# Moving the four query and key projections of the attention pass from plain fp32 matmuls to split float32r products, with added setup splits, a GpSimd low part and a small Vector reordering

A Trainium2 kernel in raw Bass, reviewed for correctness before it was run.

## The reference

~~~python
import numpy as np
import jax
import jax.numpy as jnp
def _softmax(x, axis=-1):
    return jax.nn.softmax(x, axis=axis)
def _gelu(x):
    return jax.nn.gelu(x, approximate=True)
def _silu(x):
    return jax.nn.silu(x)
def _sigmoid(x):
    return jax.nn.sigmoid(x)
def _layernorm(x, axis=-1, eps=1e-05):
    m = jnp.mean(x, axis=axis, keepdims=True)
    v = jnp.var(x, axis=axis, keepdims=True)
    return (x - m) / jnp.sqrt(v + eps)
def _scatter_add(tgt, idx, src, axis=0):
    return tgt.at[idx].add(src)
def _segment_sum(src, seg, n):
    return jax.ops.segment_sum(src, seg, n)
kernel_name = 'mk_seq_postln_d1_jaxref_r8_c05897'
def setup_inputs(seed: int=0):
    np.random.seed(seed)
    _w = jnp.asarray
    def _L0_attn_setup():
        import jax, jax.numpy as jnp
        import numpy as np
        ROPE_THETA = 10000.0
        N_HEAD = 16
        def _rope(x, theta):
            T, D = (x.shape[-2], x.shape[-1])
            pos = jnp.arange(T, dtype=jnp.float32)
            inv_freq = 1.0 / theta ** (jnp.arange(0, D, 2, dtype=jnp.float32) / D)
            freqs = pos[:, None] * inv_freq[None, :]
            cos = jnp.cos(freqs).astype(x.dtype)[None, None]
            sin = jnp.sin(freqs).astype(x.dtype)[None, None]
            x_even = x[..., ::2]
            x_odd = x[..., 1::2]
            rot = jnp.stack((x_even * cos - x_odd * sin, x_even * sin + x_odd * cos), axis=-1)
            return rot.reshape(x.shape)
        key = jax.random.key(seed)
        ks = jax.random.split(key, 5)
        B, T, E = (4, 256, 128)
        s = 0.02
        return {'x': jax.random.normal(ks[0], (B, T, E), jnp.float32), 'Wqkv': jax.random.normal(ks[1], (E, 3 * E), jnp.float32) * s, 'bqkv': jax.random.normal(ks[2], (3 * E,), jnp.float32) * s, 'Wproj': jax.random.normal(ks[3], (E, E), jnp.float32) * s, 'bproj': jax.random.normal(ks[4], (E,), jnp.float32) * s}
    _L0_attn_in = _L0_attn_setup()
    def _L0_ffn_setup():
        import jax, jax.numpy as jnp
        import numpy as np
        from jax import lax
        DIM = 128
        N_EXPERTS = 16
        TOPK = 4
        N_GROUPS = 4
        TOPK_GROUPS = 2
        ROUTE_SCALE = 1.0
        INTER = 64
        SHARED_INTER = 2 * INTER
        def _gate(x, gate_w):
            T = x.shape[0]
            logits = x @ gate_w.T
            scores = jax.nn.softmax(logits.astype(jnp.float32), axis=-1)
            original_scores = scores
            g = scores.reshape(T, N_GROUPS, N_EXPERTS // N_GROUPS)
            group_scores = g.max(axis=-1)
            _, gidx = lax.top_k(group_scores, TOPK_GROUPS)
            gmask = jnp.zeros_like(group_scores).at[jnp.arange(T)[:, None], gidx].set(1.0)
            masked = (g * gmask[..., None]).reshape(T, N_EXPERTS)
            _, indices = lax.top_k(masked, TOPK)
            weights = jnp.take_along_axis(original_scores, indices, axis=1)
            weights = weights * ROUTE_SCALE
            return (weights.astype(x.dtype), indices)
        key = jax.random.key(seed)
        ks = jax.random.split(key, 8)
        s = lambda fan_in: 1.0 / np.sqrt(fan_in)
        return {'x': jax.random.normal(ks[0], (2, 128, DIM), dtype=jnp.float32), 'gate_w': jax.random.normal(ks[1], (N_EXPERTS, DIM), dtype=jnp.float32) * s(DIM), 'w1': jax.random.normal(ks[2], (N_EXPERTS, DIM, INTER), dtype=jnp.float32) * s(DIM), 'w2': jax.random.normal(ks[3], (N_EXPERTS, INTER, DIM), dtype=jnp.float32) * s(INTER), 'w3': jax.random.normal(ks[4], (N_EXPERTS, DIM, INTER), dtype=jnp.float32) * s(DIM), 'ws1': jax.random.normal(ks[5], (DIM, SHARED_INTER), dtype=jnp.float32) * s(DIM), 'ws2': jax.random.normal(ks[6], (SHARED_INTER, DIM), dtype=jnp.float32) * s(SHARED_INTER), 'ws3': jax.random.normal(ks[7], (DIM, SHARED_INTER), dtype=jnp.float32) * s(DIM)}
    _L0_ffn_in = _L0_ffn_setup()
    _d = {'L0_attn_x': _L0_attn_in['x'], 'L0_attn_Wqkv': _L0_attn_in['Wqkv'], 'L0_attn_bqkv': _L0_attn_in['bqkv'], 'L0_attn_Wproj': _L0_attn_in['Wproj'], 'L0_attn_bproj': _L0_attn_in['bproj'], 'L0_ffn_gate_w': _L0_ffn_in['gate_w'], 'L0_ffn_w1': _L0_ffn_in['w1'], 'L0_ffn_w2': _L0_ffn_in['w2'], 'L0_ffn_w3': _L0_ffn_in['w3'], 'L0_ffn_ws1': _L0_ffn_in['ws1'], 'L0_ffn_ws2': _L0_ffn_in['ws2'], 'L0_ffn_ws3': _L0_ffn_in['ws3']}
    _x0 = _d['L0_attn_x']
    _d['L0_attn_x'] = jax.random.normal(jax.random.fold_in(jax.random.key(seed), 1), (16, 512, 128), dtype=_x0.dtype)
    del _x0
    return _d
def reference(L0_attn_x, L0_attn_Wqkv, L0_attn_bqkv, L0_attn_Wproj, L0_attn_bproj, L0_ffn_gate_w, L0_ffn_w1, L0_ffn_w2, L0_ffn_w3, L0_ffn_ws1, L0_ffn_ws2, L0_ffn_ws3):
    def _L0_attn_ref(x, Wqkv, bqkv, Wproj, bproj):
        import jax, jax.numpy as jnp
        import numpy as np
        ROPE_THETA = 10000.0
        N_HEAD = 16
        def _rope(x, theta):
            T, D = (x.shape[-2], x.shape[-1])
            pos = jnp.arange(T, dtype=jnp.float32)
            inv_freq = 1.0 / theta ** (jnp.arange(0, D, 2, dtype=jnp.float32) / D)
            freqs = pos[:, None] * inv_freq[None, :]
            cos = jnp.cos(freqs).astype(x.dtype)[None, None]
            sin = jnp.sin(freqs).astype(x.dtype)[None, None]
            x_even = x[..., ::2]
            x_odd = x[..., 1::2]
            rot = jnp.stack((x_even * cos - x_odd * sin, x_even * sin + x_odd * cos), axis=-1)
            return rot.reshape(x.shape)
        B, T, E = x.shape
        H = N_HEAD
        D = E // H
        qkv = x @ Wqkv + bqkv
        q, k, v = jnp.split(qkv, 3, axis=-1)
        q = q.reshape(B, T, H, D).transpose(0, 2, 1, 3)
        k = k.reshape(B, T, H, D).transpose(0, 2, 1, 3)
        v = v.reshape(B, T, H, D).transpose(0, 2, 1, 3)
        q = _rope(q, ROPE_THETA)
        k = _rope(k, ROPE_THETA)
        scores = jnp.einsum('bhqd,bhkd->bhqk', q, k) * D ** (-0.5)
        causal = jnp.tril(jnp.ones((T, T), dtype=bool))
        scores = jnp.where(causal[None, None], scores, -jnp.inf)
        weights = jax.nn.softmax(scores, axis=-1)
        out = jnp.einsum('bhqk,bhkd->bhqd', weights, v)
        out = out.transpose(0, 2, 1, 3).reshape(B, T, E)
        return out @ Wproj + bproj
    def _L0_ffn_ref(x, gate_w, w1, w2, w3, ws1, ws2, ws3):
        import jax, jax.numpy as jnp
        import numpy as np
        from jax import lax
        DIM = 128
        N_EXPERTS = 16
        TOPK = 4
        N_GROUPS = 4
        TOPK_GROUPS = 2
        ROUTE_SCALE = 1.0
        INTER = 64
        SHARED_INTER = 2 * INTER
        def _gate(x, gate_w):
            T = x.shape[0]
            logits = x @ gate_w.T
            scores = jax.nn.softmax(logits.astype(jnp.float32), axis=-1)
            original_scores = scores
            g = scores.reshape(T, N_GROUPS, N_EXPERTS // N_GROUPS)
            group_scores = g.max(axis=-1)
            _, gidx = lax.top_k(group_scores, TOPK_GROUPS)
            gmask = jnp.zeros_like(group_scores).at[jnp.arange(T)[:, None], gidx].set(1.0)
            masked = (g * gmask[..., None]).reshape(T, N_EXPERTS)
            _, indices = lax.top_k(masked, TOPK)
            weights = jnp.take_along_axis(original_scores, indices, axis=1)
            weights = weights * ROUTE_SCALE
            return (weights.astype(x.dtype), indices)
        shape = x.shape
        xt = x.reshape(-1, DIM)
        T = xt.shape[0]
        weights, indices = _gate(xt, gate_w)
        c = jnp.zeros((T, N_EXPERTS), dtype=xt.dtype)
        c = c.at[jnp.arange(T)[:, None], indices].add(weights)
        h1 = jnp.einsum('td,edi->tei', xt, w1)
        h3 = jnp.einsum('td,edi->tei', xt, w3)
        a = jax.nn.silu(h1) * h3
        y = jnp.einsum('tei,eid,te->td', a, w2, c)
        z = jax.nn.silu(xt @ ws1) * (xt @ ws3) @ ws2
        return (y + z).reshape(shape)
    x = L0_attn_x
    x = _layernorm(x + _L0_attn_ref(x, L0_attn_Wqkv, L0_attn_bqkv, L0_attn_Wproj, L0_attn_bproj), axis=-1)
    x = _layernorm(x + _L0_ffn_ref(x, L0_ffn_gate_w, L0_ffn_w1, L0_ffn_w2, L0_ffn_w3, L0_ffn_ws1, L0_ffn_ws2, L0_ffn_ws3), axis=-1)
    return x
_drawn_inputs = setup_inputs
def setup_inputs(seed=0):
    import zlib
    import numpy as np
    out = dict(_drawn_inputs(seed))
    spreads = {}
    factors = {'L0_attn_Wqkv': 6.045, 'L0_attn_bqkv': 6.404, 'L0_attn_Wproj': 4.819}
    for name, (base, spread) in spreads.items():
        noise = np.random.default_rng([zlib.crc32(name.encode()), seed]).standard_normal(out[name].shape)
        drawn = base * np.exp(spread * noise) if base else spread * noise
        out[name] = jnp.asarray(drawn.astype(out[name].dtype))
    for name, factor in factors.items():
        out[name] = (out[name] * factor).astype(out[name].dtype)
    return out
~~~

## The kernel before

This version passed the check below.

Parts that the change does not touch are left out, as marked.

~~~python
from contextlib import ExitStack
import numpy as np
import concourse.bass as bass
from concourse import mybir
ALU = mybir.AluOpType
ACT = mybir.ActivationFunctionType
F32 = mybir.dt.float32
F32R = mybir.dt.float32r
BF16 = mybir.dt.bfloat16
I32 = mybir.dt.int32
AX_X = mybir.AxisListType.X
P = 128
B, T, E = 16, 512, 128
H, D = 16, 8
G, HG = 4, 4
TT = T // P
SPLIT = 3
NPROD = SPLIT * SPLIT
KROWS = NPROD * D
KA = 96
MROW = 96
NEXP, INTER = 16, 64
NCH = NEXP * INTER // P
NGRP, EPG = 4, 4
TOP_GROUPS, TOP_EXPERTS = 2, 4
SCALE = float(D) ** -0.5
EPS = 1e-5
MASKED = -3.0e38
BF16_ONES = float(np.uint32(0x3F803F80).view(np.float32))
SETUP_DVE = 17
SETUP_BIAS = 11
A_UNITS = 11
B_UNITS = 5
A_SPLIT = [(0, 2), (2, 4), (4, 6), (6, 8), (8, 11)]
C_ID, C_COS, C_SIN, C_MASK = 0, P, P + T, P + 2 * T
C_SEL = C_MASK + P
C_L16 = C_SEL + NCH * P
C_L4 = C_L16 + NEXP * NEXP
C_END = C_L4 + NGRP * NGRP
# ... lines 40 to 56 left out
ITEMS = [("xt", 2), ("m1", 0), ("q", 2), ("qr", 2), ("ta3", -1), ("k", 2), ("m2", 0), ("kr", 2), ("tb", -1),
         ("ta0", 0), ("tc", -1), ("m3", 0), ("v", 2), ("ta1", 0), ("m0", 1), ("td", -1), ("te", -1), ("ta2", 0)]
AT = {(0, 0): "xt", (0, 1): "m1", (0, 2): "q", (0, 3): "qr", (0, 4): "ta3", (1, 0): "k", (1, 1): "m2",
      (1, 2): "kr", (1, 3): "tb", (1, 4): "ta0", (2, 0): "tc", (2, 1): "m3", (2, 2): "v", (2, 4): "ta1",
      (3, 1): "m0", (3, 2): "td", (3, 3): "te", (3, 4): "ta2"}
SHIFT = dict(ITEMS)
ORDER = [n for n, _ in ITEMS]
LOOP = range(3, B - 3)
def exists(b, shift):
    return not isinstance(b, int) or 0 <= b + shift < B
def item_no(b, name):
    if isinstance(b, int):
        before = sum(exists(s, sh) for s in range(-2, b) for _, sh in ITEMS)
# ... lines 70 to 76 left out
ROUTER_START, ROUTER_GROUPS, ROUTER_EXPERTS = 4, 5, 8
class Chain:
    def __init__(self, engine, semaphore):
        self.engine, self.semaphore, self.base, self.n = engine, semaphore, 0, 0
    def __call__(self, instruction):
        instruction.then_inc(self.semaphore, 1)
        self.n += 1
    def wait(self, alone=False):
        if isinstance(self.base, int) and self.base + self.n == 0:
            return
# ... lines 87 to 106 left out
def layer_kernel(nc, x, wqkv, bqkv, wproj, bproj, gate_w, w1, w2, w3, ws1, ws2, ws3, consts, out):
    with ExitStack() as ctx:
        def sb(name, shape, dt=F32):
            return ctx.enter_context(nc.sbuf_tensor(name, shape, dt))
        def dram(name, shape, dt):
            return nc.dram_tensor(name, shape, dt, kind="Internal").ap()
# ... lines 113 to 115 left out
            "w3h": sb("w3h", [P, (NCH + 1) * P], F32R), "w3l": sb("w3l", [P, (NCH + 1) * P], F32R),
            "w2h": sb("w2h", [P, (NCH + 1) * P], F32R), "w2l": sb("w2l", [P, (NCH + 1) * P], F32R),
            "selb": sb("selb", [SPLIT * NEXP, NCH, P], BF16), "identb": sb("identb", [P, P], BF16),
            "less": sb("less", [P, C_END - C_L16]),
            "x1t_d": dram("x1t_d", [B, P, T], F32),
            "e_d": dram("e_d", [B, P, TT * NEXP], F32),
        }
        attention_pass(nc, w, x, wqkv, bqkv, wproj, bproj, gate_w, w1, w2, w3, ws1, ws2, ws3, consts)
        expert_pass(nc, w, out)
def norm_seed(nc, chain, mv, small, done):
    y, t, var, half = (small[:, n, :] for n in range(4))
    chain(nc.vector.tensor_scalar(var, mv[:, :, 1], EPS, None, ALU.add))
    chain.wait()
    chain(nc.vector.tensor_scalar(t.bitcast(I32), var.bitcast(I32), 1, None, ALU.logical_shift_right))
    chain(nc.vector.tensor_scalar(half, var, -0.5, None, ALU.mult))
    chain.wait()
    nc.vector.tensor_scalar(y.bitcast(I32), t.bitcast(I32), -1.0, float(0x5F3759DF), ALU.mult, ALU.add).then_inc(done, 1)
def norm_newton(nc, chain, small):
    y, t, half = (small[:, n, :] for n in (0, 1, 3))
    chain(nc.gpsimd.tensor_tensor(t, y, y, ALU.mult))
    chain.wait()
    chain(nc.gpsimd.tensor_tensor(t, t, half, ALU.mult))
    chain.wait(alone=True)
    chain(nc.gpsimd.tensor_scalar(t, t, 1.5, None, ALU.add))
    chain.wait()
    chain(nc.gpsimd.tensor_tensor(y, y, t, ALU.mult))
    chain.wait()
NEWTON = 3
def attention_pass(nc, w, x, wqkv, bqkv, wproj, bproj, gate_w, w1, w2, w3, ws1, ws2, ws3, consts):
    ctx = ExitStack()
    with ctx:
        def sb(name, shape, dt=F32):
            return ctx.enter_context(nc.sbuf_tensor(name, shape, dt))
        def sem(name):
            return ctx.enter_context(nc.semaphore(name))
        identf, identb = w["identf"], w["identb"]
        wraw = sb("wraw", [P, 3 * E])
        wrope = sb("wrope", [P, 4, P])
        brow = sb("brow", [1, 3 * E])
        brope = sb("brope", [1, 4, P])
        bprow = sb("bprow", [1, E])
        ones = sb("ones", [1, P])
        bcol = sb("bcol", [P, 4])
        bv = sb("bv", [P, E])
        bp = sb("bp", [P, E])
        wp = sb("wp", [P, E])
        gwrow = sb("gwrow", [NEXP, E])
        gwt = sb("gwt", [P, NEXP])
        cos = sb("cos", [P, T])
        sin = sb("sin", [P, T])
        maskf = sb("maskf", [P, P])
        maskb = sb("maskb", [P, P], BF16)
        self_ = sb("self_", [SPLIT * NEXP, NCH * P])
        wraw1 = sb("wraw1", [P, (NCH + 1) * P])
        wraw3 = sb("wraw3", [P, (NCH + 1) * P])
        wraw2 = sb("wraw2", [P, (NCH + 1) * P])
        EXPERT_WEIGHTS = ((wraw1, w["w1h"], w["w1l"]), (wraw3, w["w3h"], w["w3l"]), (wraw2, w["w2h"], w["w2l"]))
        x_in = sb("x_in", [P, TT, E])
        xt = sb("xt", [P, T])
        rope_cos = sb("rope_cos", [P, 2, T])
        rope_sin = sb("rope_sin", [P, 2, T])
        roped = sb("roped", [P, 2, T])
        rest = sb("rest", [P, 2, T])
        parts = sb("parts", [P, 2, SPLIT, T], BF16)
        qs = sb("qs", [P, G, HG * T], BF16)
        ks = sb("ks", [P, G, HG * T], BF16)
        vfresh = sb("vfresh", [P, TT, E])
        vstage = sb("vstage", [P, TT, E])
        v = sb("v", [P, G, TT, HG, 32])
# ... lines 185 to 204 left out
        bounce = nc.dram_tensor("bounce", [B, 2, NPROD, P, T], BF16, kind="Internal").ap()
        psA = [ctx.enter_context(nc.psum_tensor(f"psA{i}", [P, T], F32)) for i in range(2)]
        psB = [ctx.enter_context(nc.psum_tensor(f"psB{i}", [P, 2 * T], F32)) for i in range(2)]
        psO = ctx.enter_context(nc.psum_tensor("psO", [P, T], F32))
        psM = ctx.enter_context(nc.psum_tensor("psM", [P, T], F32))
# ... lines 210 to 225 left out
        a_reduced = sem("a_reduced")
        negm_ready = sem("negm_ready")
        b_scored = sem("b_scored")
        exp_done = sem("exp_done")
        causal_done = sem("causal_done")
        pv_done = sem("pv_done")
        ot_copied = sem("ot_copied")
        v_moved = sem("v_moved")
        v_copied = sem("v_copied")
        roped_ready = sem("roped_ready")
        part0_ready = sem("part0_ready")
        rest_ready = sem("rest_ready")
        part1_ready = sem("part1_ready")
        item_full = sem("item_full")
        item_free = sem("item_free")
        xb_ready = sem("xb_ready")
        x1_ready = sem("x1_ready")
        ez_ready = sem("ez_ready")
        x1t_stored = sem("x1t_stored")
# ... lines 245 to 251 left out
        def _(sp):
            for dst, src in (
                (wraw[:, :], wqkv), (brow[:, :], bqkv.rearrange("(a n) -> a n", a=1)), (identf[:, :], consts[:, C_ID:C_ID + P]),
            ):
                sp.dma_start(dst, src).then_inc(wqkv_in, 16)
            sp.dma_start(x_in[:, :, :], xv[0]).then_inc(x_in_loaded, 16)
            for dst, src in (
# ... lines 259 to 261 left out
            ):
                sp.dma_start(dst, src).then_inc(consts_in, 16)
            for dst, src in (
                (wp[:, :], wproj), (self_[:, :], consts[0:SPLIT * NEXP, C_SEL:C_L16]),
# ... lines 266 to 271 left out
            ):
                sp.dma_start(dst, src).then_inc(weights_in, 16)
            def load_group(b, g):
                wait_alone(sp, bounced, 96 * (b + 1))
                if exists(b, -1):
                    wait_alone(sp, b_scored, 20 * b - 20 + 5 * g + 5)
                for side, dst in ((0, qs), (1, ks)):
                    sp.dma_start(dst[0:KROWS, g, :],
                                 bounce[b, side][:, 32 * g:32 * g + 32, :].rearrange("a (d h) t -> a d (h t)", h=HG)
                                 ).then_inc(qk_loaded[g], 16)
            def load_mrows(b, g, body, item):
                wait_alone(sp, item_free, item_no(body, item))
                sp.dma_start(qs[MROW:MROW + SPLIT, g, :], mrows[:, :]).then_inc(mrows_loaded[g], 16)
            def bounce_parts(b, side):
# ... lines 286 to 289 left out
            def step(b):
# ... lines 291 to 301 left out
                if exists(b, 3):
                    wait_alone(sp, item_full, item_no(b, "xt"))
                    sp.dma_start(x_in[:, :, :], xv[b + 3]).then_inc(x_in_loaded, 16)
                if exists(b, 2):
# ... lines 306 to 315 left out
                if exists(b, -1):
                    wait_alone(sp, item_free, item_no(b, "td"))
                    sp.dma_start(w["x1t_d"][b - 1], x1t[:, :]).then_inc(x1t_stored, 16)
                    wait_alone(sp, ez_ready, b)
# ... lines 320 to 324 left out
        def _(pool):
            nc.gpsimd.memset(ks[:, :, :].bitcast(F32), 0.0).then_inc(setup_pool, 1)
            pool.wait_ge(setup_pool, 1)
            nc.gpsimd.memset(ks[MROW:MROW + SPLIT, :, :].bitcast(F32), BF16_ONES).then_inc(setup_pool, 1)
            pool.wait_ge(setup_pool, 2)
            def split(part, b, side):
                n = 2 * (b + 2) + side
                if part == 0:
                    pool.wait_ge(item_free, item_no(b, ("qr", "kr")[side]))
                    nc.gpsimd.tensor_tensor(roped[:, side, :], rope_cos[:, side, :], rope_sin[:, side, :],
                                            ALU.add).then_inc(roped_ready, 1)
                elif part == 1:
                    pool.wait_ge(part0_ready, n + 1)
                    nc.gpsimd.tensor_tensor(rest[:, side, :], roped[:, side, :], parts[:, side, 0, :],
                                            ALU.subtract).then_inc(rest_ready, 1)
                else:
                    pool.wait_ge(part1_ready, n + 1)
                    nc.gpsimd.tensor_tensor(parts[:, side, 2, :], rest[:, side, :], parts[:, side, 1, :],
                                            ALU.subtract).then_inc(parts_ready, 1)
            chain = Chain(pool, pool_own)
            chain.per = 4 * NEWTON
# ... lines 346 to 348 left out
            def step(b):
                for t in range(G):
                    for u in range(B_UNITS):
                        if exists(b, 0):
                            wait_alone(pool, exp_done, 20 * b + 5 * t + u + 1)
                            unit = probs[:, t % 2, u, :]
                            if u < HG:
                                causal(unit.rearrange("p (a n) -> p a n", n=T)[:, :, 0:P], 2)
                                causal(unit[:, T + 384:2 * T].rearrange("p (a n) -> p a n", a=1), 1).then_inc(causal_done, 1)
                            else:
                                causal(unit.rearrange("p (a n) -> p a n", a=HG)[:, :, 0:P], HG).then_inc(causal_done, 1)
                        if isinstance(b, int) and b == -1 and t == 0 and u < len(EXPERT_WEIGHTS):
                            raw, high, low = EXPERT_WEIGHTS[u]
                            pool.wait_ge(weights_rounded, u + 1)
                            nc.gpsimd.tensor_tensor(low[:, :], raw[:, :], high[:, :].bitcast(F32),
                                                    ALU.subtract).then_inc(weights_low, 1)
                        for side, first in ((0, 4), (1, 9)):
                            if exists(b, 2) and 5 * t + u - first in (0, 2, 4):
                                split((5 * t + u - first) // 2, b, side)
                        if (t, u) == (2, 4) and exists(b, -1):
                            pool.wait_ge(seed_ready, b)
                            for _ in range(NEWTON):
                                norm_newton(nc, chain, small)
                        if (t, u) == (1, 1) and exists(b, -1):
                            pool.wait_ge(xres_loaded, 16 * b)
                            if exists(b, -2):
                                pool.wait_ge(item_free, item_no(b - 1, "tc"))
                            nc.gpsimd.tensor_tensor(xb[:, :, :], xres[:, :, :],
                                                    bp[:, :].rearrange("p (a n) -> p a n", a=1).broadcast_to([P, TT, E]),
                                                    ALU.add).then_inc(xb_ready, 1)
            pool.wait_ge(setup_dve, SETUP_DVE)
            run_steps(pool, step, chain)
        @block.scalar
        def _(act):
            def round_part(part, b, side):
                n = 2 * (b + 2) + side
                if part == 0:
                    act.wait_ge(roped_ready, n + 1)
                    if exists(b, 1):
                        act.wait_ge(bounced, 96 * (b + 2))
                    nc.scalar.copy(parts[:, side, 0, :], roped[:, side, :]).then_inc(part0_ready, 1)
                else:
                    act.wait_ge(rest_ready, n + 1)
                    nc.scalar.copy(parts[:, side, 1, :], rest[:, side, :]).then_inc(part1_ready, 1)
            def copy_v(b, g):
                act.wait_ge(v_moved, b + 1)
# ... lines 395 to 399 left out
            def step(b):
                for t in range(G):
                    for u in range(B_UNITS):
# ... lines 403 to 411 left out
                        if isinstance(b, int) and b == -1 and t == 0 and u < len(EXPERT_WEIGHTS):
                            act.wait_ge(weights_in, 16 * 9)
                            raw, high, _ = EXPERT_WEIGHTS[u]
                            nc.scalar.copy(high[:, :], raw[:, :]).then_inc(weights_rounded, 1)
                            if u == 0:
                                nc.scalar.copy(w["selb"][:, :, :].rearrange("p c n -> p (c n)"),
                                               self_[:, :]).then_inc(selb_ready, 1)
                        if u == 3 and exists(b, 0 if t else -1):
                            act.wait_ge(pv_done, 4 * b + t)
                            before = (b, ("ta3", "ta0", "ta1")[t - 1]) if t else (b - 1, "ta2")
                            if exists(before[0], SHIFT[before[1]]):
                                act.wait_ge(item_full, item_no(*before))
                            nc.scalar.copy(ot[:, :], psO[:, :]).then_inc(ot_copied, 1)
                        if (t, u) == (3, 4) and exists(b, -1):
                            act.wait_ge(item_free, item_no(b, "te"))
                            if exists(b, -2):
                                act.wait_ge(ez_stored, 16 * (b - 1))
                            nc.scalar.activation(ez[:, :], z[:, :, :].rearrange("p t e -> p (t e)"), ACT.Exp).then_inc(ez_ready, 1)
                        item = AT.get((t, u))
                        if item in ("tb", "xt", "td") and exists(b, SHIFT[item]):
                            act.wait_ge(item_full, item_no(b, item))
                            if item == "td" and exists(b, -2):
                                act.wait_ge(x1t_stored, 16 * (b - 1))
                            dst = {"tb": ot2, "xt": xt, "td": x1t}[item]
                            nc.scalar.copy(dst[:, :], psM[:, :]).then_inc(item_free, 1)
                        for side, first in ((0, 5), (1, 10)):
                            if exists(b, 2) and 5 * t + u - first in (0, 2):
                                round_part((5 * t + u - first) // 2, b, side)
                        for at, ahead, g in (((0, 1), 0, 2), ((1, 0), 0, 3), ((2, 1), 1, 0), ((3, 1), 1, 1)):
                            if (t, u) == at and exists(b, ahead):
                                copy_v(b + ahead, g)
                        if (t, u) == (1, 1) and exists(b, 1):
                            act.wait_ge(item_free, item_no(b - 1, "v"))
                            if exists(b, 0):
                                act.wait_ge(v_copied, 4 * b + 4)
                            nc.scalar.copy(vstage[:, :, :], vfresh[:, :, :]).then_inc(v_moved, 1)
            act.wait_ge(setup_dve, 3)
            run_steps(act, step)
        @block.tensor
        def _(pe):
            pe.wait_ge(setup_dve, SETUP_BIAS)
            pe.wait_ge(consts_in, 16 * 5)
            for i in range(4):
                nc.tensor.matmul(psM[:, i:i + 1], brope[0:1, i, :], ones[0:1, 0:1], start=True, stop=True)
            nc.tensor.matmul(psM[:, 8:8 + E], ones[0:1, :], brow[0:1, 2 * E:3 * E], start=True, stop=True)
            nc.tensor.matmul(psM[:, 136:136 + E], ones[0:1, :], bprow[0:1, :], start=True, stop=True)
            nc.tensor.transpose(psM[:, 264:264 + NEXP], gwrow[:, :], identf[0:NEXP, 0:NEXP]).then_inc(setup_pe, 1)
            pe.wait_ge(setup_dve, SETUP_DVE)
            pe.wait_ge(setup_pool, 2)
            def item(b, name):
                no = item_no(b, name)
                if not (isinstance(no, int) and no == 1):
                    wait_alone(pe, item_free, no - 1)
                if name in ("m0", "m1", "m2", "m3"):
                    g = int(name[1])
# ... lines 467 to 469 left out
                elif name == "xt":
                    pe.wait_ge(x_in_loaded, 16 * (b + 3))
                    for t in range(TT):
                        last = nc.tensor.transpose(psM[:, P * t:P * t + P], x_in[:, t, :], identf[:, :])
                elif name == "v":
                    for t in range(TT):
                        last = nc.tensor.matmul(psM[:, P * t:P * t + P], xt[:, P * t:P * t + P], wraw[:, 2 * E:3 * E],
                                                start=True, stop=True)
                elif name in ("q", "qr", "k", "kr"):
                    last = nc.tensor.matmul(psM[:, :], wrope[:, ("q", "qr", "k", "kr").index(name), :], xt[:, :],
                                            start=True, stop=True)
                elif name[:2] == "ta":
                    g = int(name[2])
                    pe.wait_ge(ot_copied, 4 * (b + SHIFT[name]) + g + 1)
                    for t in range(TT):
                        last = nc.tensor.transpose(psM[:, P * t:P * t + P], ot[:, P * t:P * t + P], identf[:, :])
                elif name == "tb":
                    for t in range(TT):
                        last = nc.tensor.transpose(psM[:, P * t:P * t + P], o[:, t, :], identf[:, :])
                elif name == "tc":
# ... lines 490 to 501 left out
                last.then_inc(item_full, 1)
            def score_a(b, g, unit):
                if unit < 8:
                    qt, heads = (3, [unit]) if unit < 4 else (2, [unit - 4])
# ... lines 506 to 573 left out
        def _(dve):
            chain = Chain(dve, dve_own)
            chain.per = 4 * 3 + 4 + 1 + 2 * TT + 3
            nc.vector.memset(qs[:, :, :].bitcast(F32), 0.0).then_inc(setup_dve, 1)
            nc.vector.memset(v[:, :, :, :, :], 0.0).then_inc(setup_dve, 1)
            dve.wait_ge(setup_dve, 2)
            nc.vector.memset(v[:, :, :, :, D:D + 1], 1.0).then_inc(setup_dve, 1)
            dve.wait_ge(wqkv_in, 16 * 3)
            nc.vector.tensor_copy(identb[:, :], identf[:, :]).then_inc(setup_dve, 1)
            nc.vector.memset(ones[:, :], 1.0).then_inc(setup_dve, 1)
            def spread(dst, src):
                plain = dst[:, 0, :].rearrange("p (g d h) -> p g h d", g=G, d=D)
                turned = dst[:, 1, :].rearrange("p (g d two h) -> p g h d two", g=G, d=D // 2, two=2)
# ... lines 587 to 589 left out
                nc.vector.tensor_scalar(turned[:, :, :, :, 0], pairs[:, :, :, :, 1], -1.0, None, ALU.mult)
                last = nc.vector.tensor_copy(turned[:, :, :, :, 1], pairs[:, :, :, :, 0])
                last.then_inc(setup_dve, 1)
            for side in range(2):
                spread(wrope[:, 2 * side:2 * side + 2, :], wraw[:, E * side:E * side + E])
                spread(brope[:, 2 * side:2 * side + 2, :], brow[:, E * side:E * side + E])
            dve.wait_ge(consts_in, 16 * 5)
            nc.vector.tensor_copy(maskb[:, :], maskf[:, :]).then_inc(setup_dve, 1)
            nc.vector.memset(st[:, :, :], 0.0).then_inc(setup_dve, 1)
            dve.wait_ge(setup_pe, 1)
            nc.vector.tensor_copy(bcol[:, :], psM[:, 0:4]).then_inc(setup_dve, 1)
            nc.vector.tensor_copy(bv[:, :], psM[:, 8:8 + E]).then_inc(setup_dve, 1)
            nc.vector.tensor_copy(bp[:, :], psM[:, 136:136 + E]).then_inc(setup_dve, 1)
            nc.vector.tensor_copy(gwt[:, :], psM[:, 264:264 + NEXP]).then_inc(setup_dve, 1)
            nc.vector.memset(small[:, :, :], 0.0).then_inc(setup_dve, 1)
            nc.vector.memset(mv[:, :, :], 0.0).then_inc(setup_dve, 1)
            dve.wait_ge(setup_dve, SETUP_DVE)
            def reduce_a(b, g, unit):
                dve.wait_ge(a_scored, 44 * b + 11 * g + unit + 1)
                bank = psA[(11 * g + unit) % 2]
                if unit < 8:
# ... lines 611 to 617 left out
            def split_max(b, g):
# ... lines 619 to 626 left out
                chain.wait()
                nc.vector.tensor_tensor(negm[:, 2, :], mrest[:, 0, :], negm[:, 1, :], ALU.subtract).then_inc(negm_ready, 1)
            def item(b, name):
                dve.wait_ge(item_full, item_no(b, name))
                if name in ("m0", "m1", "m2", "m3"):
                    g = int(name[1])
                    if g:
                        dve.wait_ge(mrows_loaded[g - 1], 16 * (b + 1))
                    elif exists(b, 0):
                        dve.wait_ge(mrows_loaded[3], 16 * (b + 1))
                    nc.vector.tensor_copy(mrows[:, :], psM[:, :].bitcast(BF16)[0:SPLIT * HG * TT, 0:P]).then_inc(item_free, 1)
                elif name == "v":
                    if exists(b, 1):
                        dve.wait_ge(v_moved, b + 2)
                    nc.vector.tensor_tensor(vfresh[:, :, :], psM[:, :].rearrange("p (t e) -> p t e", t=TT),
                                            bv[:, :].rearrange("p (a n) -> p a n", a=1).broadcast_to([P, TT, E]),
                                            ALU.add).then_inc(item_free, 1)
                elif name in ("q", "qr", "k", "kr"):
                    side, turned = name[0] == "k", len(name) == 2
# ... lines 646 to 648 left out
                    nc.vector.scalar_tensor_tensor(out=dst[:, int(side), :], in0=psM[:, :],
                                                   scalar=bcol[:, 2 * side + turned:2 * side + turned + 1],
                                                   in1=table[:, :], op0=ALU.add, op1=ALU.mult).then_inc(item_free, 1)
                elif name[:2] == "ta":
                    g = int(name[2])
# ... lines 654 to 656 left out
                    nc.vector.tensor_tensor(o[:, :, 32 * g:32 * g + 32].rearrange("p t (h d) -> p t h d", h=HG),
                                            got[:, :, :, 0:D],
                                            rden[:, :, :].rearrange("p t (h a) -> p t h a", a=1).broadcast_to([P, TT, HG, D]),
                                            ALU.mult).then_inc(item_free, 1)
                elif name == "tc":
                    dve.wait_ge(xb_ready, b)
                    nc.vector.tensor_tensor(r[:, :, :], psM[:, :].rearrange("p (t e) -> p t e", t=TT), xb[:, :, :],
                                            ALU.add).then_inc(item_free, 1)
                elif name == "te":
                    logits = psM[:, 0:TT * NEXP].rearrange("p (t e) -> p t e", t=TT)
# ... lines 667 to 670 left out
                    nc.vector.tensor_tensor(z[:, :, :], logits,
                                            lmax[:, :].rearrange("p (t a) -> p t a", a=1).broadcast_to([P, TT, NEXP]),
                                            ALU.subtract).then_inc(item_free, 1)
            def step(b):
                for t in range(G):
                    for u in range(B_UNITS):
                        ahead, gm = (0, t + 1) if t < 3 else (1, 0)
                        if u == 0 and exists(b, ahead):
                            split_max(b + ahead, gm)
                        ahead, ga = (0, t + 2) if t < 2 else (1, t - 2)
                        units = range(*A_SPLIT[u]) if exists(b, ahead) else ()
                        for unit in units[:1]:
                            reduce_a(b + ahead, ga, unit)
                        if exists(b, -1):
                            if (t, u) == (2, 1):
                                dve.wait_ge(item_free, item_no(b, "tc"))
                                for n in range(TT):
                                    chain(nc.vector.bn_stats(st[:, n, :], r[:, n, :]))
                            if (t, u) == (2, 2):
                                chain.wait(alone=True)
                                for n in range(TT):
                                    chain(nc.vector.bn_aggr(mv[:, n, :], st[:, n, :]))
# ... lines 693 to 695 left out
                            if (t, u) in ((3, 1), (3, 2)):
                                if u == 1:
                                    dve.wait_ge(pool_own, 4 * NEWTON * b)
                                    if exists(b, -2):
                                        dve.wait_ge(item_full, item_no(b - 1, "td"))
                                for n in (2 * u - 2, 2 * u - 1):
                                    last = nc.vector.tensor_scalar(x1[:, n, :], r[:, n, :], mv[:, n, 0:1],
                                                                   small[:, 0, n:n + 1], ALU.subtract, ALU.mult)
                                if u == 2:
                                    last.then_inc(x1_ready, 1)
                        for unit in units[1:]:
                            reduce_a(b + ahead, ga, unit)
                        name = AT.get((t, u))
                        if name and name not in ("tb", "xt", "td") and exists(b, SHIFT[name]):
                            item(b, name)
            run_steps(dve, step, chain)
def expert_pass(nc, w, out):
    NC1 = NCH + 1
    LAG = 3
    A_BUFS, PART_BUFS = 3, 6
    assert 2 * NC1 % PART_BUFS == 0
    ctx = ExitStack()
    with ctx:
        def sb(name, shape, dt=F32):
            return ctx.enter_context(nc.sbuf_tensor(name, shape, dt))
        def sem(name):
            return ctx.enter_context(nc.semaphore(name))
# ... lines 723 to 754 left out
        psH1 = [ctx.enter_context(nc.psum_tensor(f"psH1_{i}", [P, T], F32)) for i in range(2)]
        psH3 = [ctx.enter_context(nc.psum_tensor(f"psH3_{i}", [P, T], F32)) for i in range(2)]
        psC = [ctx.enter_context(nc.psum_tensor(f"psC_{i}", [P, T], F32)) for i in range(2)]
        psY = ctx.enter_context(nc.psum_tensor("psY", [P, T], F32))
        psM = ctx.enter_context(nc.psum_tensor("psM2", [P, T], F32))
# ... lines 760 to 835 left out
        def _(pool):
# ... lines 837 to 840 left out
            def expert_differences(b):
                pool.wait_ge(masked_ready, b + 1)
                nc.gpsimd.tensor_tensor(
                    ed[:, :, :, :], masked[:, :, :].rearrange("p t (a f) -> p t a f", a=1).broadcast_to([P, TT, NEXP, NEXP]),
                    masked[:, :, :].rearrange("p t (e a) -> p t e a", a=1).broadcast_to([P, TT, NEXP, NEXP]),
                    ALU.subtract).then_inc(ed_ready, 1)
            def step(b, par):
                for ch in range(NC1):
                    n, k = NC1 * b + ch, nth(par, ch)
                    if ch == NCH and follows(b, 2):
                        expert_differences(b + 2)
                    pool.wait_ge(ah_ready, n + 1)
                    nc.gpsimd.tensor_tensor(al[k % PART_BUFS][:, :], a[k % A_BUFS][:, :], ah[k % PART_BUFS][:, :].bitcast(F32),
                                            ALU.subtract).then_inc(al_ready, 1)
                    if ch == 5 and follows(b, 1):
                        low_x(b + 1, 1 - par)
# ... lines 857 to 861 left out
        def _(act):
            def high_x(b, par):
                act.wait_ge(x1t_loaded[par], (b - par) * 8 + 16)
                if not (isinstance(b, int) and b < 2):
                    act.wait_ge(hc_ready, NC1 * (b - 1))
                nc.scalar.copy(xh[par][:, :], x1t[par][:, :]).then_inc(xh_ready, 1)
            def copy_ct(b, par):
                act.wait_ge(ct_transposed, b + 1)
                nc.scalar.copy(ct[par][:, :], psC[1 - par][:, :].bitcast(BF16)[0:SPLIT * NEXP, 0:T]).then_inc(ct_copied, 1)
            def normalise(b, half):
                if half == 0:
# ... lines 873 to 880 left out
            def silu(b, par, ch):
                n, k = NC1 * b + ch, nth(par, ch)
                act.wait_ge(h1_ready, n + 1)
                if from_chunk(n, 2):
                    act.wait_ge(a_ready, n - 1)
                nc.scalar.activation(s[k % 2][:, :], psH1[k % 2][:, :], ACT.Silu).then_inc(silu_ready, 1)
            def high_a(b, par, ch):
                n, k = NC1 * b + ch, nth(par, ch)
                act.wait_ge(a_ready, n + 1)
                if from_chunk(n, PART_BUFS):
                    act.wait_ge(y_added, n - PART_BUFS + 1)
                nc.scalar.copy(ah[k % PART_BUFS][:, :], a[k % A_BUFS][:, :]).then_inc(ah_ready, 1)
            def step(b, par):
                for ch in range(NC1):
# ... lines 895 to 913 left out
        def _(pe):
# ... lines 915 to 920 left out
                                               cparts[:, t, :, :].rearrange("p s e -> p (s e)"), identb[:, :])
                last.then_inc(ct_transposed, 1)
            def turn_y(b):
                pe.wait_ge(yt_ready, b + 1)
                if not first(b):
                    pe.wait_ge(res_ready, b)
                for t in range(TT):
                    last = nc.tensor.transpose(psM[:, P * t:P * t + P], yt[:, P * t:P * t + P], identf[:, :])
                last.then_inc(y_turned, 1)
            def product(dst, high, low, right_high, right_low, start=True, stop=True):
                nc.tensor.matmul(dst, high, right_high, start=start, stop=False)
                nc.tensor.matmul(dst, high, right_low, start=False, stop=False)
                return nc.tensor.matmul(dst, low, right_high, start=False, stop=stop)
            def hidden(b, par, ch):
                n, k = NC1 * b + ch, nth(par, ch)
                at = slice(P * ch, P * ch + P)
                if from_chunk(n, 2):
                    pe.wait_ge(a_ready, n - 1)
                product(psH1[k % 2][:, :], w["w1h"][:, at], w["w1l"][:, at], xh[par][:, :], xl[par][:, :]).then_inc(h1_ready, 1)
                last = product(psH3[k % 2][:, :], w["w3h"][:, at], w["w3l"][:, at], xh[par][:, :], xl[par][:, :])
                if ch == 0:
                    pe.wait_ge(ct_copied, b + 1)
                if ch < NCH:
                    last = nc.tensor.matmul(psC[k % 2][:, :], w["selb"][:, ch, :], ct[par][:, :], start=True, stop=True)
                last.then_inc(hc_ready, 1)
            def down(b, par, ch):
                n, k = NC1 * b + ch, nth(par, ch)
                at = slice(P * ch, P * ch + P)
                pe.wait_ge(al_ready, n + 1)
                if ch == 0 and not first(b):
                    pe.wait_ge(yt_ready, b)
                product(psY[:, :], w["w2h"][:, at], w["w2l"][:, at], ah[k % PART_BUFS][:, :], al[k % PART_BUFS][:, :],
                        start=(ch == 0), stop=(ch == NCH)).then_inc(y_added, 1)
            def step(b, par):
                pe.wait_ge(xl_ready, b + 1)
                for ch in range(NC1):
                    hidden(b, par, ch)
                    if ch == 3 and not first(b):
                        turn_y(b - 1)
                    if ch >= LAG:
                        down(b, par, ch - LAG)
# ... lines 962 to 971 left out
        def _(dve):
# ... lines 973 to 1016 left out
            def router_experts(b, par, n):
# ... lines 1018 to 1033 left out
                else:
                    nc.vector.tensor_tensor(cparts[:, :, 2, :], crest[:, :, :], cparts[:, :, 1, :],
                                            ALU.subtract).then_inc(cparts_ready, 1)
            def norm_step(b, par, n):
                var, half, y, t = (small[:, m, :] for m in (2, 3, 0, 1))
# ... lines 1039 to 1073 left out
            NORM_STEPS = 6 + 3 * NEWTON + 1
            NORM_BEFORE = {4: 0, 7: 1, 8: 2, 9: 3, 10: 4, 11: 5, 12: 6, 13: 8, 14: 10, 15: 12, 16: 14}
            NORM_BEHIND = {12: 7, 13: 9, 14: 11, 15: 13, 16: 15}
            EXPERT_SLOTS = {1: 0, 3: 1, 5: 2, 7: 3, 8: 4, 9: 5, 10: 6, 11: 7}
            START_AT, GROUPS_AT = 7, 11
# ... lines 1079 to 1120 left out
_INS = ["L0_attn_x", "L0_attn_Wqkv", "L0_attn_bqkv", "L0_attn_Wproj", "L0_attn_bproj", "L0_ffn_gate_w",
        "L0_ffn_w1", "L0_ffn_w2", "L0_ffn_w3", "L0_ffn_ws1", "L0_ffn_ws2", "L0_ffn_ws3"]
_OUTS = [((B, T, E), "float32")]
def kernel(**inputs):
# ... lines 1125 to 1131 left out
    for name, a in arrays.items():
        args.append(nc.dram_tensor(name, a.shape, mybir.dt.from_np(a.dtype), kind="ExternalInput").ap())
    for i, (shape, dtype) in enumerate(_OUTS):
        args.append(nc.dram_tensor(f"out_{i}", shape, mybir.dt.from_np(np.dtype(dtype)), kind="ExternalOutput").ap())
# ... lines 1136 to 1139 left out
~~~

## The change

The q, qr, k and kr projections stop using fp32 matmuls and use the three-term float32r product that the expert pass already has. The rope weights are split once in setup into `wropeh` and `wropel`. Each transposed batch is split into `xth` on ScalarE and `xtl` on GpSimd, and `product` becomes a shared module function. At slot (3, 2) the Vector engine finishes `x1` before its score reductions, so that the `td` transpose can start sooner.

~~~diff
--- before.py
+++ after.py
@@ -26,9 +26,9 @@
 SCALE = float(D) ** -0.5
 EPS = 1e-5
 MASKED = -3.0e38
 BF16_ONES = float(np.uint32(0x3F803F80).view(np.float32))
-SETUP_DVE = 17
+SETUP_DVE = 19
 SETUP_BIAS = 11
 A_UNITS = 11
 B_UNITS = 5
 A_SPLIT = [(0, 2), (2, 4), (4, 6), (6, 8), (8, 11)]
@@ -121,8 +121,12 @@
             "e_d": dram("e_d", [B, P, TT * NEXP], F32),
         }
         attention_pass(nc, w, x, wqkv, bqkv, wproj, bproj, gate_w, w1, w2, w3, ws1, ws2, ws3, consts)
         expert_pass(nc, w, out)
+def product(nc, dst, high, low, right_high, right_low, start=True, stop=True):
+    nc.tensor.matmul(dst, high, right_high, start=start, stop=False)
+    nc.tensor.matmul(dst, high, right_low, start=False, stop=False)
+    return nc.tensor.matmul(dst, low, right_high, start=False, stop=stop)
 def norm_seed(nc, chain, mv, small, done):
     y, t, var, half = (small[:, n, :] for n in range(4))
     chain(nc.vector.tensor_scalar(var, mv[:, :, 1], EPS, None, ALU.add))
     chain.wait()
@@ -150,8 +154,10 @@
             return ctx.enter_context(nc.semaphore(name))
         identf, identb = w["identf"], w["identb"]
         wraw = sb("wraw", [P, 3 * E])
         wrope = sb("wrope", [P, 4, P])
+        wropeh = sb("wropeh", [P, 4, P], F32R)
+        wropel = sb("wropel", [P, 4, P], F32R)
         brow = sb("brow", [1, 3 * E])
         brope = sb("brope", [1, 4, P])
         bprow = sb("bprow", [1, E])
         ones = sb("ones", [1, P])
@@ -171,8 +177,10 @@
         wraw2 = sb("wraw2", [P, (NCH + 1) * P])
         EXPERT_WEIGHTS = ((wraw1, w["w1h"], w["w1l"]), (wraw3, w["w3h"], w["w3l"]), (wraw2, w["w2h"], w["w2l"]))
         x_in = sb("x_in", [P, TT, E])
         xt = sb("xt", [P, T])
+        xth = sb("xth", [P, T], F32R)
+        xtl = sb("xtl", [P, T], F32R)
         rope_cos = sb("rope_cos", [P, 2, T])
         rope_sin = sb("rope_sin", [P, 2, T])
         roped = sb("roped", [P, 2, T])
         rest = sb("rest", [P, 2, T])
@@ -231,8 +239,9 @@
         pv_done = sem("pv_done")
         ot_copied = sem("ot_copied")
         v_moved = sem("v_moved")
         v_copied = sem("v_copied")
+        xtl_ready = sem("xtl_ready")
         roped_ready = sem("roped_ready")
         part0_ready = sem("part0_ready")
         rest_ready = sem("rest_ready")
         part1_ready = sem("part1_ready")
@@ -364,8 +373,12 @@
                                                     ALU.subtract).then_inc(weights_low, 1)
                         for side, first in ((0, 4), (1, 9)):
                             if exists(b, 2) and 5 * t + u - first in (0, 2, 4):
                                 split((5 * t + u - first) // 2, b, side)
+                        if (t, u) == (0, 1) and exists(b, 2):
+                            pool.wait_ge(item_free, item_no(b, "xt"))
+                            nc.gpsimd.tensor_tensor(xtl[:, :], xt[:, :], xth[:, :].bitcast(F32),
+                                                    ALU.subtract).then_inc(xtl_ready, 1)
                         if (t, u) == (2, 4) and exists(b, -1):
                             pool.wait_ge(seed_ready, b)
                             for _ in range(NEWTON):
                                 norm_newton(nc, chain, small)
@@ -431,8 +444,10 @@
                         if item in ("tb", "xt", "td") and exists(b, SHIFT[item]):
                             act.wait_ge(item_full, item_no(b, item))
                             if item == "td" and exists(b, -2):
                                 act.wait_ge(x1t_stored, 16 * (b - 1))
+                            if item == "xt":
+                                nc.scalar.copy(xth[:, :], psM[:, :])
                             dst = {"tb": ot2, "xt": xt, "td": x1t}[item]
                             nc.scalar.copy(dst[:, :], psM[:, :]).then_inc(item_free, 1)
                         for side, first in ((0, 5), (1, 10)):
                             if exists(b, 2) and 5 * t + u - first in (0, 2):
@@ -475,10 +490,12 @@
                     for t in range(TT):
                         last = nc.tensor.matmul(psM[:, P * t:P * t + P], xt[:, P * t:P * t + P], wraw[:, 2 * E:3 * E],
                                                 start=True, stop=True)
                 elif name in ("q", "qr", "k", "kr"):
-                    last = nc.tensor.matmul(psM[:, :], wrope[:, ("q", "qr", "k", "kr").index(name), :], xt[:, :],
-                                            start=True, stop=True)
+                    i = ("q", "qr", "k", "kr").index(name)
+                    if name == "q":
+                        pe.wait_ge(xtl_ready, b + 3)
+                    last = product(nc, psM[:, :], wropeh[:, i, :], wropel[:, i, :], xth[:, :], xtl[:, :])
                 elif name[:2] == "ta":
                     g = int(name[2])
                     pe.wait_ge(ot_copied, 4 * (b + SHIFT[name]) + g + 1)
                     for t in range(TT):
@@ -595,8 +612,13 @@
                 spread(brope[:, 2 * side:2 * side + 2, :], brow[:, E * side:E * side + E])
             dve.wait_ge(consts_in, 16 * 5)
             nc.vector.tensor_copy(maskb[:, :], maskf[:, :]).then_inc(setup_dve, 1)
             nc.vector.memset(st[:, :, :], 0.0).then_inc(setup_dve, 1)
+            dve.wait_ge(setup_dve, SETUP_BIAS)
+            nc.vector.tensor_copy(wropeh[:, :, :], wrope[:, :, :]).then_inc(setup_dve, 1)
+            dve.wait_ge(setup_dve, SETUP_BIAS + 1)
+            nc.vector.tensor_tensor(wropel[:, :, :], wrope[:, :, :], wropeh[:, :, :].bitcast(F32),
+                                    ALU.subtract).then_inc(setup_dve, 1)
             dve.wait_ge(setup_pe, 1)
             nc.vector.tensor_copy(bcol[:, :], psM[:, 0:4]).then_inc(setup_dve, 1)
             nc.vector.tensor_copy(bv[:, :], psM[:, 8:8 + E]).then_inc(setup_dve, 1)
             nc.vector.tensor_copy(bp[:, :], psM[:, 136:136 + E]).then_inc(setup_dve, 1)
@@ -678,9 +700,10 @@
                         if u == 0 and exists(b, ahead):
                             split_max(b + ahead, gm)
                         ahead, ga = (0, t + 2) if t < 2 else (1, t - 2)
                         units = range(*A_SPLIT[u]) if exists(b, ahead) else ()
-                        for unit in units[:1]:
+                        early = (t, u) == (3, 2)
+                        for unit in units[:1] if not early else ():
                             reduce_a(b + ahead, ga, unit)
                         if exists(b, -1):
                             if (t, u) == (2, 1):
                                 dve.wait_ge(item_free, item_no(b, "tc"))
@@ -702,9 +725,9 @@
                                     last = nc.vector.tensor_scalar(x1[:, n, :], r[:, n, :], mv[:, n, 0:1],
                                                                    small[:, 0, n:n + 1], ALU.subtract, ALU.mult)
                                 if u == 2:
                                     last.then_inc(x1_ready, 1)
-                        for unit in units[1:]:
+                        for unit in units[1:] if not early else units:
                             reduce_a(b + ahead, ga, unit)
                         name = AT.get((t, u))
                         if name and name not in ("tb", "xt", "td") and exists(b, SHIFT[name]):
                             item(b, name)
@@ -926,19 +949,15 @@
                     pe.wait_ge(res_ready, b)
                 for t in range(TT):
                     last = nc.tensor.transpose(psM[:, P * t:P * t + P], yt[:, P * t:P * t + P], identf[:, :])
                 last.then_inc(y_turned, 1)
-            def product(dst, high, low, right_high, right_low, start=True, stop=True):
-                nc.tensor.matmul(dst, high, right_high, start=start, stop=False)
-                nc.tensor.matmul(dst, high, right_low, start=False, stop=False)
-                return nc.tensor.matmul(dst, low, right_high, start=False, stop=stop)
             def hidden(b, par, ch):
                 n, k = NC1 * b + ch, nth(par, ch)
                 at = slice(P * ch, P * ch + P)
                 if from_chunk(n, 2):
                     pe.wait_ge(a_ready, n - 1)
-                product(psH1[k % 2][:, :], w["w1h"][:, at], w["w1l"][:, at], xh[par][:, :], xl[par][:, :]).then_inc(h1_ready, 1)
-                last = product(psH3[k % 2][:, :], w["w3h"][:, at], w["w3l"][:, at], xh[par][:, :], xl[par][:, :])
+                product(nc, psH1[k % 2][:, :], w["w1h"][:, at], w["w1l"][:, at], xh[par][:, :], xl[par][:, :]).then_inc(h1_ready, 1)
+                last = product(nc, psH3[k % 2][:, :], w["w3h"][:, at], w["w3l"][:, at], xh[par][:, :], xl[par][:, :])
                 if ch == 0:
                     pe.wait_ge(ct_copied, b + 1)
                 if ch < NCH:
                     last = nc.tensor.matmul(psC[k % 2][:, :], w["selb"][:, ch, :], ct[par][:, :], start=True, stop=True)
@@ -948,9 +967,9 @@
                 at = slice(P * ch, P * ch + P)
                 pe.wait_ge(al_ready, n + 1)
                 if ch == 0 and not first(b):
                     pe.wait_ge(yt_ready, b)
-                product(psY[:, :], w["w2h"][:, at], w["w2l"][:, at], ah[k % PART_BUFS][:, :], al[k % PART_BUFS][:, :],
+                product(nc, psY[:, :], w["w2h"][:, at], w["w2l"][:, at], ah[k % PART_BUFS][:, :], al[k % PART_BUFS][:, :],
                         start=(ch == 0), stop=(ch == NCH)).then_inc(y_added, 1)
             def step(b, par):
                 pe.wait_ge(xl_ready, b + 1)
                 for ch in range(NC1):
~~~

## The check

The check is the build for the chip, then a run in the instruction-level simulator with its race detector on. The run must end, and the outputs must be finite and agree with the reference within bounds. The ways it can end:

A. it passes
B. a data race: two accesses to the same memory (SBUF, PSUM or DRAM) that nothing orders, a PSUM bank conflict among them
C. a semaphore race: a wait that different increments can meet, or an increment or clear that is not ordered with a wait and can change what the wait sees
D. deadlock or hang: instructions wait on each other for ever, whether the build finds the cycle, the simulator stops, or the run times out
E. NaN or inf turns up in an output or on the way
F. wrong values: finite, but they differ from the reference by more than the check allows
G. a read of memory that was never written or still holds another tile's data, or an access out of bounds
H. the build refuses the kernel: no space, an operand or instruction that the hardware rules do not allow, or a check of the builder such as low-precision accumulation
I. the chip stops the program with an error

## The review, before the run

**Setup counts.** The visible Vector increments are five up to `ones`, four from `spread`, then `maskb` (10) and `st` (11).
- `SETUP_BIAS = 11` therefore still covers `wrope` and `brope`.
- The new copy makes 12 and the new subtract 13. `bcol`, `bv`, `bp` and `gwt` make 17, and `small` and `mv` make 19, which matches `SETUP_DVE = 19`.
- `wropel` reads `wropeh` only after `dve.wait_ge(setup_dve, SETUP_BIAS + 1)`.
- PE's setup matmuls need only 11, so DVE's wait on `setup_pe` closes no cycle. PE reads the split weights after 19.

**xt and xth.** ScalarE writes `xth`, then `xt`, and only the second copy increments `item_free`. ScalarE finishes in order, so the increment covers both. The kernel already relies on this form with `x1` and `spread`.
- PE's next item waits for `item_free`, so `psM` is not overwritten between the two reads.
- Old PE readers: the `xt` transposes of step b follow `kr` and `v` of step b-1 in PE order, and ScalarE waits for `item_full`.
- Old GpSimd reader: `q` of step b-1 waited for `xtl_ready`, and the later `xt` item follows it on PE. The chain GpSimd, PE, ScalarE is complete.

**xtl.** GpSimd writes after `pool.wait_ge(item_free, item_no(b, "xt"))`. That count implies the PE transposes of step b, which come after `kr` of step b-1, the last reader. PE reads after `pe.wait_ge(xtl_ready, b + 3)`. Step -2 gives 1 and step 13 gives 16, one increment per step under the same `exists(b, 2)`. `qr`, `k` and `kr` follow `q` on PE.

**item_free as a count.** It has two incrementing engines, but each PE item waits for `no - 1`, so the increments are serial. The new wait is of the same kind as the one in `split`.

**Deadlock.** `q` at (0, 2) now needs GpSimd's slot (0, 1). That slot needs `exp_done` 20b+2, hence the score of unit (0, 1), and ScalarE's `xt` at (0, 0). By the slot table both precede `q`.
- At b = -1 GpSimd also waits for `weights_rounded` 2. ScalarE supplies that at (0, 1) after a DMA wait, with nothing depending on `q`.
- The PE loop body is not shown, so its order is inferred from `AT` and `ITEMS`. This place deserves the least trust.

**Vector reorder at (3, 2).** Units 4 and 5 now both follow the `x1` writes. Those writes have no wait at u == 2; their waits stand at (3, 1). Order among reductions and among chained instructions is unchanged, and so is the chain count. The conditional iterables parse as intended and also work with an empty `units`.

**PSUM.** Each product is three matmuls of 512 columns into the one-bank `psM`, with start on the first and stop on the last. The first clears the written bits of the whole bank, as the Trainium skill page on PSUM describes, and no other group is open there.

**Operand rules.** Both operands are F32R, as in the expert pass, and are written as F32R by copies or subtracts. The low parts read the high parts through `.bitcast(F32)`. The Vector inputs all start at partition 0. All three visible expert calls of `product` now pass `nc`.

**Space.** The new tiles add 4 × 2 KiB per partition. The listed tiles come to about 105 kB, the shared weights to 32 kB, and the hidden ones (`probs` about 41 kB, eight 2 KiB tiles, small ones) to about 60 kB. That is roughly 197 kB before and 205 kB after. The skill page on SBUF puts the usable size near 208 KiB, or 213 kB. It fits, on an estimate.

**Numerics.** Only low times low is dropped. With about 12 bits per part the lost term is near 2^-24 relative, close to fp32 rounding. A router near-tie could flip, but hardly more often than before. `v` still uses the full fp32 `xt`.

Chances: A 83%, B 3%, C 1%, D 3%, E 0.5%, F 4%, G 0.5%, H 4.5%, I 0.5%.

Forecast: A

## The result

The version passed the check.

## Which parts matter

Each of these was run through the same check:

- the change without its part at lines 479 to 599 (from `last = nc.tensor.matmul(psM[:, :], wrope[:, ("q", "qr", "k", "kr").ind`) of the kernel before: deadlocked ("DeadlockException: Deadlock detected! / simulate(): machine quiescent with 17 timeline(s) still parked — deadlock: /   core 0 I-1304: parked on SemWait { wait: SyncWait { sync_type: semaphore, id: 136, ant_name: Some("item_full"), wait_mode: sem_ge_imm, wait_value: Some(1), wait_reg: None }, receive_overhead_ns: 8 }")
- the change without its part at lines 930 to 952 (from `def product(dst, high, low, right_high, right_low, start=True, stop=Tr`) of the kernel before: passed the check

## Why

The change passed, and two runs with a part left out show one part that the rest of the change needs and one that it does not.

**Setup counter.** `SETUP_DVE` goes from 17 to 19 because setup gains two increments, the copy into `wropeh` and the subtract into `wropel`. Vector counts 11 through the `st` memset, 12 and 13 for the two new instructions, 17 after `gwt`, and 19 after the `small` and `mv` memsets.

The run without lines 479 to 599 drops the two new instructions together with the PE product, but keeps the constant at 19. Vector then gives only 17 increments.
- In code order, Vector's last increment is the `mv` memset. Its own `dve.wait_ge(setup_dve, SETUP_DVE)` follows.
- PE passes its first wait at 11, runs the setup matmuls, and stops at `pe.wait_ge(setup_dve, SETUP_DVE)`. That wait stands before its first item, so `last.then_inc(item_full, 1)` is never reached.
- GpSimd stops on the same count before its steps.
- ScalarE needs only 3, goes on, and meets `act.wait_ge(item_full, item_no(b, "xt"))`. SP has the same wait. The first `xt` is item 1.

The printed line, `item_full` with `wait_value: Some(1)`, fits either ScalarE or SP. It is a symptom; the missing increments are on `setup_dve`. The other parked timelines are not printed.

**Split of the weights.** `dve.wait_ge(setup_dve, SETUP_BIAS)` orders the copy after `spread`. The wait for `SETUP_BIAS + 1` orders the subtract after the copy. Without the second wait, the subtract could read `wropeh` before it is written (not run).

**`xth` and `xt`.** ScalarE copies `psM` twice and increments `item_free` only on the second copy, into `xt`. Had the increment stood on the first copy, PE could have overwritten `psM` during the second one, and GpSimd could have read an old `xt` (not run).

**`xtl`.** GpSimd writes after `pool.wait_ge(item_free, item_no(b, "xt"))`. PE reads after `pe.wait_ge(xtl_ready, b + 3)`. The first step is b = -2, which waits for 1; b = 13 waits for 16. There is one increment per step under the same `exists(b, 2)`. Reuse is safe because the next `xt` item follows `q`, `qr`, `k` and `kr` of the step before on PE. A value one too low would let `q` read the previous batch's low part; one too high could not be met even at the first step, since the second increment needs the next `xt` item, which follows `q` on PE (neither run).

**PSUM.** The three matmuls of `product` accumulate into `psM`, with start on the first only. A start on a later one would have dropped the earlier terms (not run).

**The moved helper.** Without lines 930 to 952, the expert pass keeps its local `product` and the old calls, and the check still passes. For the expert pass that move is tidying. Changing only the definition or only the calls would have mismatched the arguments (not run).

**Not settled.** No run isolates the PE product from the setup split, the `xtl_ready` wait, or the Vector reorder at slot (3, 2). PE's full loop order is in lines left out, and no timing is shown.

## On a chip

A pass in the simulator does not show the real precision of the float32r products on silicon; nothing shown here states how many bits such an operand keeps. It also leaves open whether the `xth` write, which carries no increment of its own, has always landed when the later `xt` copy increments `item_free`. The skill page on PSUM calls ScalarE's queue strictly FIFO, but nothing shown measures this pair of writes.

## The review in hindsight

The forecast of A was right. The step that the runs bear out most directly is the setup count: "The new copy makes 12 and the new subtract 13", up to 19, "which matches `SETUP_DVE = 19`". The run without lines 479 to 599 confirms that this agreement is vital, since 17 increments against a wait for 19 stop the kernel.

The review also noted that all three visible expert calls pass `nc`. The second run shows the older local form would have passed too, so that part carried no risk once definition and calls agreed.

The review gave its least trust to PE's loop order around `q`. The pass bears out its inference from `AT` and `ITEMS`, without showing the order itself.

One unsupported step is in the numerics: "With about 12 bits per part" is stated as a fact, although nothing shown gives the width of float32r. The firmer support was the expert pass, which already used the same three-term product on the same operand type and passed. The space total was labelled an estimate, and the build accepted the kernel.

## What to carry to other kernels

When setup gains or loses an instruction that increments a shared counter, recount every increment against every constant that waits on it; two missing increments stopped the version without lines 479 to 599. Read a deadlock report backwards: the semaphore it prints may be several waits away from the one that lacks increments. When a helper moves to another scope, check its definition and all its calls as one unit.
